# Clean-up of the fused attention and FFN kernel: the semaphore declarations and the layout of long statements on the SP, ACT, DVE and PE streams

A Trainium2 kernel in raw Bass, reviewed for correctness before it was run.

## The reference

~~~python
import numpy as np
import jax
import jax.numpy as jnp
def _softmax(x, axis=-1):
    return jax.nn.softmax(x, axis=axis)
def _gelu(x):
    return jax.nn.gelu(x, approximate=True)
def _silu(x):
    return jax.nn.silu(x)
def _sigmoid(x):
    return jax.nn.sigmoid(x)
def _layernorm(x, axis=-1, eps=1e-05):
    m = jnp.mean(x, axis=axis, keepdims=True)
    v = jnp.var(x, axis=axis, keepdims=True)
    return (x - m) / jnp.sqrt(v + eps)
def _scatter_add(tgt, idx, src, axis=0):
    return tgt.at[idx].add(src)
def _segment_sum(src, seg, n):
    return jax.ops.segment_sum(src, seg, n)
kernel_name = 'mk_prb_d1_jaxref_r8_41c45a'
def setup_inputs(seed: int=0):
    np.random.seed(seed)
    _w = jnp.asarray
    def _L0_attn_setup():
        import jax, jax.numpy as jnp
        import numpy as np
        D_MODEL = 128
        NUM_HEADS = 16
        HEAD_DIM = D_MODEL // NUM_HEADS
        BATCH = 64
        SEQ = 64
        def _rope(x):
            B, S, D = x.shape
            half = D // 2
            inv_freq = 1.0 / 10000.0 ** (jnp.arange(half, dtype=jnp.float32) / half)
            ang = jnp.arange(S, dtype=jnp.float32)[:, None] * inv_freq[None, :]
            cos, sin = (jnp.cos(ang), jnp.sin(ang))
            xe, xo = (x[..., 0::2], x[..., 1::2])
            out_e = xe * cos - xo * sin
            out_o = xe * sin + xo * cos
            return jnp.stack([out_e, out_o], axis=-1).reshape(B, S, D)
        key = jax.random.key(seed)
        ks = jax.random.split(key, 9)
        s = 1.0 / np.sqrt(D_MODEL)
        return {'x': jax.random.normal(ks[0], (BATCH, SEQ, D_MODEL), dtype=jnp.float32), 'Wq': jax.random.normal(ks[1], (D_MODEL, D_MODEL), dtype=jnp.float32) * s, 'bq': jax.random.normal(ks[2], (D_MODEL,), dtype=jnp.float32) * s, 'Wk': jax.random.normal(ks[3], (D_MODEL, D_MODEL), dtype=jnp.float32) * s, 'bk': jax.random.normal(ks[4], (D_MODEL,), dtype=jnp.float32) * s, 'Wv': jax.random.normal(ks[5], (D_MODEL, D_MODEL), dtype=jnp.float32) * s, 'bv': jax.random.normal(ks[6], (D_MODEL,), dtype=jnp.float32) * s, 'Wo': jax.random.normal(ks[7], (D_MODEL, D_MODEL), dtype=jnp.float32) * s, 'bo': jax.random.normal(ks[8], (D_MODEL,), dtype=jnp.float32) * s}
    _L0_attn_in = _L0_attn_setup()
    def _L0_ffn_setup():
        import jax, jax.numpy as jnp
        import numpy as np
        FP8_MAX = 448.0
        def quant_fp8(x):
            amax = jnp.max(jnp.abs(x)).astype(jnp.float32)
            scale = jnp.minimum(FP8_MAX / jnp.maximum(amax, 1e-12), FP8_MAX)
            x_fp8 = jnp.clip(x * scale, -FP8_MAX, FP8_MAX).astype(jnp.float8_e4m3fn)
            return (x_fp8, 1.0 / scale)
        key = jax.random.key(seed)
        k1, k2, k3 = jax.random.split(key, 3)
        B, S, IN, OUT = (4, 1024, 128, 128)
        input = jax.random.normal(k1, (B, S, IN), dtype=jnp.float32)
        bound = 1.0 / np.sqrt(IN)
        weight = jax.random.uniform(k2, (OUT, IN), dtype=jnp.float32, minval=-bound, maxval=bound)
        bias = jax.random.uniform(k3, (OUT,), dtype=jnp.float32, minval=-bound, maxval=bound)
        return {'input': input, 'weight': weight, 'bias': bias}
    _L0_ffn_in = _L0_ffn_setup()
    _d = {'L0_attn_x': _L0_attn_in['x'], 'L0_attn_Wq': _L0_attn_in['Wq'], 'L0_attn_bq': _L0_attn_in['bq'], 'L0_attn_Wk': _L0_attn_in['Wk'], 'L0_attn_bk': _L0_attn_in['bk'], 'L0_attn_Wv': _L0_attn_in['Wv'], 'L0_attn_bv': _L0_attn_in['bv'], 'L0_attn_Wo': _L0_attn_in['Wo'], 'L0_attn_bo': _L0_attn_in['bo'], 'L0_ffn_weight': _L0_ffn_in['weight'], 'L0_ffn_bias': _L0_ffn_in['bias']}
    _x0 = _d['L0_attn_x']
    _d['L0_attn_x'] = jax.random.normal(jax.random.fold_in(jax.random.key(seed), 1), (32, 256, 128), dtype=_x0.dtype)
    del _x0
    return _d
def reference(L0_attn_x, L0_attn_Wq, L0_attn_bq, L0_attn_Wk, L0_attn_bk, L0_attn_Wv, L0_attn_bv, L0_attn_Wo, L0_attn_bo, L0_ffn_weight, L0_ffn_bias):
    def _L0_attn_ref(x, Wq, bq, Wk, bk, Wv, bv, Wo, bo):
        import jax, jax.numpy as jnp
        import numpy as np
        D_MODEL = 128
        NUM_HEADS = 16
        HEAD_DIM = D_MODEL // NUM_HEADS
        BATCH = 64
        SEQ = 64
        def _rope(x):
            B, S, D = x.shape
            half = D // 2
            inv_freq = 1.0 / 10000.0 ** (jnp.arange(half, dtype=jnp.float32) / half)
            ang = jnp.arange(S, dtype=jnp.float32)[:, None] * inv_freq[None, :]
            cos, sin = (jnp.cos(ang), jnp.sin(ang))
            xe, xo = (x[..., 0::2], x[..., 1::2])
            out_e = xe * cos - xo * sin
            out_o = xe * sin + xo * cos
            return jnp.stack([out_e, out_o], axis=-1).reshape(B, S, D)
        B, S, D = x.shape
        q = _rope(x @ Wq.T + bq)
        k = _rope(x @ Wk.T + bk)
        v = x @ Wv.T + bv
        q = q.reshape(B, S, NUM_HEADS, HEAD_DIM).transpose(0, 2, 1, 3)
        k = k.reshape(B, S, NUM_HEADS, HEAD_DIM).transpose(0, 2, 1, 3)
        v = v.reshape(B, S, NUM_HEADS, HEAD_DIM).transpose(0, 2, 1, 3)
        scale = 1.0 / np.sqrt(HEAD_DIM)
        scores = jnp.einsum('bhqd,bhkd->bhqk', q, k) * scale
        attn = jax.nn.softmax(scores, axis=-1)
        vals = jnp.einsum('bhqk,bhkd->bhqd', attn, v)
        vals = vals.transpose(0, 2, 1, 3).reshape(B, S, D)
        return vals @ Wo.T + bo
    def _L0_ffn_ref(input, weight, bias):
        import jax, jax.numpy as jnp
        import numpy as np
        FP8_MAX = 448.0
        def quant_fp8(x):
            amax = jnp.max(jnp.abs(x)).astype(jnp.float32)
            scale = jnp.minimum(FP8_MAX / jnp.maximum(amax, 1e-12), FP8_MAX)
            x_fp8 = jnp.clip(x * scale, -FP8_MAX, FP8_MAX).astype(jnp.float8_e4m3fn)
            return (x_fp8, 1.0 / scale)
        prev_shape = input.shape
        x2d = input.reshape(-1, weight.shape[1])
        w_fp8, w_scale = quant_fp8(weight)
        x_fp8, x_scale = quant_fp8(x2d)
        acc = jnp.matmul(x_fp8.astype(jnp.float32), w_fp8.astype(jnp.float32).T)
        out2d = (acc * (x_scale * w_scale) + bias).astype(jnp.bfloat16)
        out = out2d.reshape(*prev_shape[:-1], weight.shape[0]).astype(input.dtype)
        return out
    x = L0_attn_x
    xn = _layernorm(x, axis=-1)
    x = x + _L0_attn_ref(xn, L0_attn_Wq, L0_attn_bq, L0_attn_Wk, L0_attn_bk, L0_attn_Wv, L0_attn_bv, L0_attn_Wo, L0_attn_bo) + _L0_ffn_ref(xn, L0_ffn_weight, L0_ffn_bias)
    return x
_drawn_inputs = setup_inputs
def setup_inputs(seed=0):
    import zlib
    import numpy as np
    out = dict(_drawn_inputs(seed))
    spreads = {}
    factors = {'L0_attn_bq': 6.245, 'L0_attn_bk': 8.0}
    for name, (base, spread) in spreads.items():
        noise = np.random.default_rng([zlib.crc32(name.encode()), seed]).standard_normal(out[name].shape)
        drawn = base * np.exp(spread * noise) if base else spread * noise
        out[name] = jnp.asarray(drawn.astype(out[name].dtype))
    for name, factor in factors.items():
        out[name] = (out[name] * factor).astype(out[name].dtype)
    return out
~~~

## The kernel before

This version passed the check below.

Parts that the change does not touch are left out, as marked.

~~~python
LOG={}
from contextlib import ExitStack
import concourse.bass as bass
from concourse import mybir
ALU = mybir.AluOpType
ACT = mybir.ActivationFunctionType
AX = mybir.AxisListType
F32 = mybir.dt.float32
F16 = mybir.dt.float16
BF16 = mybir.dt.bfloat16
I32 = mybir.dt.int32
P = 128
BATCH, SEQ, HEADS = 32, 256, 16
HEAD = P // HEADS
TILES = BATCH * SEQ // P
QUADS = HEADS // 4
SCALE = HEAD ** -0.5
EPS = 1e-5
FP8_MAX = 448.0
MAGIC = 1.5 * 2.0 ** 20
TINY = 2.0 ** -6
EXPONENT = 0x7F800000
LEAD = 5
UNROLL = 4
ROUNDS = BATCH // UNROLL
GROUP = 8
GROUPS = TILES // GROUP
GROUP_BUFS = 4
DVE_TILES, ACT_TILES = 2, 3
T_ID, T_COS, T_SIN, T_FLAG = 0, P, P + SEQ, P + 3 * SEQ
T_COLS = T_FLAG + 1
EVEN = {1: ("turn_heads", -2), 2: ("out", -2), 4: ("turn_maxima", 1), 5: ("turn_values", -1), 6: ("k", 4)}
ODD = {1: ("turn_heads", -2), 2: ("out", -2), 3: ("v", 1), 4: ("turn_maxima", 1), 5: ("turn_values", -1),
       6: ("q", 5)}
NORM_GROUPS = {(-4, 1): 2, (-4, 3): 3, (-4, 5): 4, (-4, 6): 5, (-4, 7): 6, (-3, 0): 7}
TURN_GROUPS = {(-4, 1): 1, (-4, 3): 2, (-4, 5): 3, (-4, 6): 4, (-4, 7): 5, (-3, 0): 6, (-2, 4): 7}
LARGEST_OF_GROUPS = {(-4, 1): 1, (-4, 3): 2, (-4, 5): 3, (-4, 6): 4, (-4, 7): 5, (-3, 0): 6, (-2, 6): 7}
FIRST_JOBS = {(-4, 3): ("q", 0), (-4, 5): ("k", 0), (-2, 5): ("q", 2), (-2, 6): ("k", 2), (-1, 0): ("v", 0),
# ... lines 39 to 52 left out
def attention_and_ffn(nc, tables, x, wq, bq, wk, bk, wv, bv, wo, bo, wf, bf, out):
# ... lines 54 to 88 left out
    with ExitStack() as ctx:
        def sbuf(name, shape, dt):
            return ctx.enter_context(nc.sbuf_tensor(name, shape, dt))
        def psum(name, shape, dt):
            return ctx.enter_context(nc.psum_tensor(name, shape, dt))
        def sem(name):
            return ctx.enter_context(nc.semaphore(name))
        scratch = [[nc.dram_tensor(f"scratch_{n}{r}", [P, 2, 4, SEQ], F16, kind="Internal").ap()
# ... lines 97 to 100 left out
        identb = sbuf("identb", [P, P], BF16)
        raw = sbuf("raw", [P, 5, P], F32)
        wo_order = sbuf("wo_order", [P, P], F32)
        wqT = sbuf("wqT", [P, P], F32)
# ... lines 105 to 107 left out
        w8 = sbuf("w8", [P, P], BF16)
        w8T = sbuf("w8T", [P, P], BF16)
        bias_rows = sbuf("bias_rows", [3, 4, P], F32)
        bias_cols = sbuf("bias_cols", [P, 3, 3], F32)
        bv_wide = sbuf("bv_wide", [P, P], F32)
        bo_rows = sbuf("bo_rows", [P, P], F32)
# ... lines 114 to 140 left out
        inverse = sbuf("inverse", [P, 32], F32)
        heads = sbuf("heads", [P, SEQ], F32)
        headsT = sbuf("headsT", [P, SEQ], F32)
        x8_scaled = sbuf("x8_scaled", [P, SEQ], F32)
        x8_clipped = sbuf("x8_clipped", [P, SEQ], F32)
        x8_magic = sbuf("x8_magic", [P, 2, SEQ], F32)
        x8_sum = sbuf("x8_sum", [P, SEQ], F32)
        x8 = sbuf("x8", [P, 2, SEQ], BF16)
        x_rows = sbuf("x_rows", [P, 2, 2, P], F32)
        x_bias = sbuf("x_bias", [P, 2, P], F32)
        ffn = sbuf("ffn", [P, 2, P], BF16)
        attn = sbuf("attn", [P, 2, P], F32)
        result = sbuf("result", [P, 2, 2, P], F32)
        ps_rows = [psum(f"ps_rows{r}", [P, 4, SEQ], F32) for r in range(2)]
        ps_cols = [psum(f"ps_cols{r}", [P, 2 * SEQ], F32) for r in range(2)]
        ps_values = psum("ps_values", [P, 2 * SEQ], F32)
        ps_side = psum("ps_side", [P, 2 * SEQ], F32)
        ps_side16 = ps_side[:].bitcast(F16)
        ps_sideb = ps_side[:].bitcast(BF16)
        setup_loaded = sem("setup_loaded")
        dve_step = sem("dve_step")
        stacks_cleared = sem("stacks_cleared")
        weight_largest = sem("weight_largest")
        biases_ready = sem("biases_ready")
        bias_cols_ready = sem("bias_cols_ready")
        stats_ready = sem("stats_ready")
        pool_filled = sem("pool_filled")
        biases_turned = sem("biases_turned")
        weights_turned = sem("weights_turned")
        weights_ready = sem("weights_ready")
        fill_stored = sem("fill_stored")
        weight_reduced = sem("weight_reduced")
        weight_step = sem("weight_step")
        scale_step = sem("scale_step")
        bias_summed = sem("bias_summed")
        rows_loaded = [sem(f"rows_loaded{r}") for r in range(GROUP_BUFS)]
        variance_ready = sem("variance_ready")
        root_ready = sem("root_ready")
        rstd_ready = sem("rstd_ready")
        normalised = sem("normalised")
        pool_normalised = sem("pool_normalised")
        act_normalised = sem("act_normalised")
        act_centred = sem("act_centred")
        group_largest = sem("group_largest")
        wide_ready = sem("wide_ready")
        group_turned = sem("group_turned")
        group_copied = sem("group_copied")
        largest_ready = sem("largest_ready")
        largest_reduced = sem("largest_reduced")
        sp_passed, pool_passed, dve_passed = sem("sp_passed"), sem("pool_passed"), sem("dve_passed")
        xc_loaded = [sem(f"xc_loaded{r}") for r in range(2)]
        side_written = sem("side_written")
        side_read = sem("side_read")
        products_ready = sem("products_ready")
        pool_rotated = sem("pool_rotated")
        high_cut = sem("high_cut")
        low_cut = sem("low_cut")
        parts_stored = [sem(f"parts_stored{c}") for c in "qk"]
        stack_loaded = [sem(f"stack_loaded{r}") for r in range(UNROLL)]
        shift_loaded = [[sem(f"shift_loaded{t}{r}") for r in range(2)] for t in range(QUADS)]
        rows_scored = sem("rows_scored")
        rows_reduced = sem("rows_reduced")
        cols_scored = sem("cols_scored")
        probs_ready = sem("probs_ready")
        values_summed = sem("values_summed")
        values_copied = sem("values_copied")
        sums_inverted = sem("sums_inverted")
        x8_scaled_ready = sem("x8_scaled_ready")
        x8_exponent_ready = sem("x8_exponent_ready")
        x8_clipped_ready = sem("x8_clipped_ready")
        x8_magic_ready = sem("x8_magic_ready")
        x8_sum_ready = sem("x8_sum_ready")
        x8_ready = sem("x8_ready")
        x_loaded = [sem(f"x_loaded{r}") for r in range(2)]
        x_bias_ready = sem("x_bias_ready")
        result_ready = sem("result_ready")
        stored = [sem(f"stored{r}") for r in range(2)]
        amax_w, amax_w_all, scale_w, inv_w = (small[:, i:i + 1] for i in range(4))
        amax_x, amax_x_all, scale_x, inv_x = (small[:, i:i + 1] for i in range(4, 8))
        unscale = small[:, 8:9]
        SETUP_LOADS = 11
        def even_first(ap):
            return ap.rearrange("p (i two) -> p two i", two=2)
        def turned_rows(r, half):
            return ps_cols[half][:] if r else ps_rows[1][:, 2 * half:2 * half + 2].rearrange("p a b -> p (a b)")
        block = ctx.enter_context(nc.Block())
        @block.sync
        def _(sp):
            def until_dma(semaphore, value):
                until(sp, semaphore, value)
                if not isinstance(value, int):
                    pass_wait(sp, sp_passed)
            sp.dma_start(table[:], tables).then_inc(setup_loaded, 16)
            for i, w in enumerate((wq, wk, wv, wo, wf)):
                sp.dma_start(raw[:, i, :], w).then_inc(setup_loaded, 16)
            for i, b in enumerate((bq, bk, bv)):
                sp.dma_start(bias_rows[i:i + 1, 0, :], b.rearrange("(one f) -> one f", one=1)).then_inc(setup_loaded, 16)
            sp.dma_start(bo_rows[:], bo.partition_broadcast(P)).then_inc(setup_loaded, 16)
            sp.dma_start(bf_rows[:], bf.partition_broadcast(P)).then_inc(setup_loaded, 16)
            until_dma(pool_filled, 5)
            for c in range(2):
                for r in range(2):
                    sp.dma_start(scratch[c][r][:, :, 3, :], fill[:, c, :].rearrange("p (two w) -> p two w", two=2))\
                      .then_inc(fill_stored, 16)
            until_dma(fill_stored, 64)
            def load_xc(it, k):
                if exists(it, k):
                    r = (k // 2) % 2
                    until_dma(group_copied, it + k // 4 + 1)
                    until_dma(side_written, side("v", it, k - 4))
                    src = xnT[:, bass.ds(batch(it, k) * SEQ, 2 * SEQ)]
                    sp.dma_start(xc[:, r, :], src).then_inc(xc_loaded[r], 16)
            def store_parts(c, it, k):
                if not exists(it, k):
                    return
                r = (k // 2) % 2
                pair = it * 2 + k // 2
                for b in range(2):
                    until_dma(stack_loaded[(k + b) % UNROLL], (it + (k - 4) // 4 + 1) * 80)
                until_dma(low_cut, pair * 2 + c + 1)
                one, two = (slice(0, 1), slice(1, 3)) if c == 0 else (slice(2, 3), slice(0, 2))
                sp.dma_start(scratch[c][r][:, :, one], parts[:, c, :, 0:1]).then_inc(parts_stored[c], 16)
                sp.dma_start(scratch[c][r][:, :, two], parts[:, c]).then_inc(parts_stored[c], 16)
            def load_stacks(it, k):
                if not exists(it, k):
                    return
                r, b, buf = (k // 2) % 2, k % 2, k % UNROLL
                pair = it * 2 + k // 2
                until_dma(cols_scored, (batch(it, k) - 3) * HEADS)
                until_dma(parts_stored[0], pair * 32 + 32)
                src = scratch[0][r].rearrange("(b t f) two c w -> b (f two c) t w", b=2, t=QUADS)
                sp.dma_start(q_stack[:, buf], src[b]).then_inc(stack_loaded[buf], 16)
                until_dma(parts_stored[1], pair * 32 + 32)
                src = scratch[1][r].rearrange("(b t f) two c w -> b (f two c) t w", b=2, t=QUADS)
                until_dma(stacks_cleared, 1)
                for j in range(4):
                    rows = slice(32 * j, 32 * j + 32)
                    sp.dma_start(k_stack[rows, buf, j:HEADS:4, :], src[b, rows])\
                      .then_inc(stack_loaded[buf], 16)
            def load_shift(it, k):
# ... lines 281 to 284 left out
                for t in range(QUADS):
                    sp.dma_start(q_stack[3:P:32, buf, t, :], max_rows[4 * t:4 * t + 4, k % 2, :])\
                      .then_inc(shift_loaded[t][k % 2], 16)
            def store_result(it, k):
                if exists(it, k):
                    until_dma(result_ready, batch(it, k) + 1)
                    dst = out[bass.ds(batch(it, k), 1)].rearrange("o (t p) d -> p (o t) d", p=P)
                    sp.dma_start(dst, result[:, k % 2]).then_inc(stored[k % 2], 16)
            def load_x(it, k):
                if exists(it, k):
                    until_dma(x_bias_ready, batch(it, k) - 1)
                    src = x[bass.ds(batch(it, k), 1)].rearrange("o (t p) d -> p (o t) d", p=P)
                    sp.dma_start(x_rows[:, k % 2], src).then_inc(x_loaded[k % 2], 16)
            def body(it):
                for k in range(0, UNROLL, 2):
# ... lines 300 to 312 left out
                    store_result(it, k - 2)
            rounds(sp, body)
            load_x(ROUNDS, -1)
            for k in (-3, -2, -1):
# ... lines 317 to 320 left out
        def _(pool):
# ... lines 322 to 337 left out
            normalise(0)
            until(pool, setup_loaded, 16 * SETUP_LOADS)
            g.memset(fill[:, 0, :], 0.0)
            g.memset(fill[:, 1, SEQ:2 * SEQ], 0.0)
            g.tensor_scalar(fill[:, 1, 0:SEQ], table[:, T_FLAG:T_FLAG + 1].to_broadcast([P, SEQ]), 1.0, None,
                            ALU.mult).then_inc(pool_filled, 1)
            until(pool, weight_largest, 1)
            g.partition_all_reduce(amax_w_all, amax_w, P, bass.bass_isa.ReduceOp.absmax).then_inc(weight_reduced, 1)
            for group in (1, 2, 3):
                normalise(group)
            def cut(c, it, k):
# ... lines 349 to 355 left out
                until(pool, parts_stored[c], (it * 2 + k // 2) * 32)
                pass_wait(pool, pool_passed)
                whole = rotated[:].rearrange("p (two w) -> p two w", two=2)
                g.tensor_scalar(parts[:, c, :, 0], whole, 1.0, None, ALU.mult).then_inc(high_cut, 1)
                until(pool, high_cut, done + 1)
                g.tensor_tensor(parts[:, c, :, 1], whole, parts[:, c, :, 0], ALU.subtract).then_inc(low_cut, 1)
            def add_bias(it, k):
                if exists(it, k):
# ... lines 364 to 366 left out
                    until(pool, side_read, side("out", it, k - 1))
                    bias = bo_rows[:].rearrange("p (one d) -> p one d", one=1).to_broadcast([P, 2, P])
                    g.tensor_tensor(x_bias[:], x_rows[:, k % 2], bias, ALU.add).then_inc(x_bias_ready, 1)
            def quantise(it, k):
# ... lines 371 to 374 left out
                until(pool, x8_exponent_ready, n)
                pass_wait(pool, pool_passed)
                g.tensor_scalar(x8_magic[:, 1, :], x8_magic[:, 0, :], TINY, MAGIC, ALU.max, ALU.mult)\
                 .then_inc(x8_magic_ready, 1)
                g.tensor_scalar(x8_clipped[:], x8_scaled[:], -FP8_MAX, None, ALU.max).then_inc(x8_clipped_ready, 1)
                until(pool, x8_magic_ready, n)
                until(pool, x8_clipped_ready, n)
                g.tensor_tensor(x8_sum[:], x8_clipped[:], x8_magic[:, 1, :], ALU.add).then_inc(x8_sum_ready, 1)
                until(pool, x8_sum_ready, n)
                until(pool, side_written, side("out", it, k - 2))
                g.tensor_tensor(x8[:, k % 2, :], x8_sum[:], x8_magic[:, 1, :], ALU.subtract).then_inc(x8_ready, 1)
            def finish(it, k):
                if exists(it, k):
# ... lines 388 to 410 left out
        def _(act):
# ... lines 412 to 449 left out
            until(act, weights_turned, 1)
            turned_weights = [ps_side[:, i * P:(i + 1) * P] for i in range(4)]
            for w, p in ((wqT, turned_weights[0]), (wkT, turned_weights[1])):
                nc.scalar.copy(w[:].rearrange("p (two i) -> p two i", two=2), even_first(p))
            nc.scalar.copy(wvT[:], turned_weights[2])
            nc.scalar.copy(woT[:], turned_weights[3]).then_inc(weights_ready, 1)
            take_root(1)
            normalise(1)
            copy_group(0)
            def exponential(it, k, h):
                if not exists(it, k):
                    return
                done = batch(it, k) * HEADS + h
                if h % 4 == 0:
                    until(act, values_summed, batch(it, k) * QUADS + h // 4 - 1)
                until(act, cols_scored, done + 1)
                nc.scalar.activation(probs[:, h % 8, :], ps_cols[h % 2][:], ACT.Exp, scale=SCALE)\
                  .then_inc(probs_ready, 1)
            def side_job(it, k, s):
                name, ahead = job(it, k, s)
                j = k + ahead
                if name not in ("q", "k", "v", "turn_maxima", "turn_heads") or not exists(it, j):
                    return
                until(act, side_written, side(name, it, j))
                if name in ("q", "k"):
                    c = int(name == "k")
                    until(act, pool_rotated, (it * 2 + j // 2) * 2 + c - 1)
                    for two in range(2):
                        cols = slice(two * SEQ, (two + 1) * SEQ)
                        ins = nc.scalar.activation(turned[:, c, 0, cols], ps_side[:, cols], ACT.Identity,
                                                   bias=bias_cols[:, two, c:c + 1])
                elif name == "turn_maxima":
                    ins = nc.scalar.copy(max_rows[:, j % 2, :], ps_side16[0:HEADS, 0:SEQ])
                elif name == "turn_heads":
                    until(act, side_written, side("out", it, j - 1))
                    ins = nc.scalar.copy(headsT[:], ps_side[:, 0:SEQ])
                else:
                    until(act, values_summed, (batch(it, j) - 2) * QUADS)
                    until(act, pool_filled, 5)
                    for b in range(2):
                        src = ps_side[:, b * SEQ:(b + 1) * SEQ].rearrange("p (a e j d) -> p a e j d", e=2, j=4, d=HEAD)
                        dst = v_pad[:, (j + b) % UNROLL].rearrange("p kt (g e j) c -> p (kt g) e j c", e=2, j=4)
                        for e in range(2):
                            ins = nc.scalar.copy(dst[:, :, e, :, 16 * e:16 * e + HEAD], src[:, :, e])
                ins.then_inc(side_read, 1)
            def copy_values(it, k):
                if exists(it, k):
                    until(act, values_summed, batch(it, k) * QUADS + QUADS)
                    until(act, side_written, side("turn_values", it, k - 1))
                    nc.scalar.copy(valuesT[:], ps_values[:]).then_inc(values_copied, 1)
            def act_batch(it, k):
                for s in range(8):
                    exponential(it, k, 2 * s)
                    exponential(it, k, 2 * s + 1)
                    if s == 1:
                        copy_values(it, k - 1)
                    if group := group_at(NORM_GROUPS, it, k, s):
                        take_root(group)
                        if GROUP_BUFS <= group + 2 < GROUPS:
                            load_group(group + 2)
                        normalise(group)
                    side_job(it, k, s)
                    if group := group_at(TURN_GROUPS, it, k, s):
                        copy_group(group)
            def body(it):
                for k in range(UNROLL):
                    act_batch(it, k)
            rounds(act, body)
            act_batch(ROUNDS, 0)
            act_batch(ROUNDS, 1)
        @block.vector
        def _(dve):
            v = nc.vector
            steps = [0]
            def step(ins):
# ... lines 525 to 546 left out
                v.tensor_scalar(minus_mean[:, r, :], moments[:, r, :, 0], -1.0, None, ALU.mult)
                v.tensor_scalar(spread[:, r, :], moments[:, r, :, 1], EPS, None, ALU.add).then_inc(variance_ready, 1)
                fill_in(0, 1, 2, 3)
                until(dve, root_ready, group + 1)
                begin(v.reciprocal(rstd[:, r, :], root[:, r, :]))
                fill_in(4)
                dve.wait_ge(dve_step, steps[0])
                begin(v.tensor_tensor(newton[:], rstd[:, r, :], rstd[:, r, :], ALU.mult))
                fill_in(5)
                dve.wait_ge(dve_step, steps[0])
                begin(v.tensor_tensor(newton[:], newton[:], spread[:, r, :], ALU.mult))
                fill_in(6)
                dve.wait_ge(dve_step, steps[0])
                begin(v.tensor_scalar(newton[:], newton[:], -0.5, 1.5, ALU.mult, ALU.add))
                dve.wait_ge(dve_step, steps[0])
                v.tensor_tensor(rstd[:, r, :], rstd[:, r, :], newton[:], ALU.mult).then_inc(rstd_ready, 1)
                fill_in(7)
                until(dve, rstd_ready, group + 1)
                until(dve, group_turned, group - 1)
                for i in range(DVE_TILES):
                    ins = v.tensor_scalar(xn[:, r, i, :], xg[:, group % GROUP_BUFS, i, :], moments[:, r, i, 0:1],
                                          rstd[:, r, i:i + 1], ALU.subtract, ALU.mult)
                ins.then_inc(normalised, 1)
            def group_max(group):
                until(dve, normalised, group + 1)
                until(dve, pool_normalised, group + 1)
                until(dve, act_normalised, group + 1)
                v.tensor_reduce(largest[:, group:group + 1], xn[:, group % 2].rearrange("p a b -> p (a b)"), AX.X,
                                ALU.max, apply_absolute_value=True).then_inc(group_largest, 1)
            v.memset(k_stack[:, 0:2].bitcast(F32), 0.0).then_inc(stacks_cleared, 1)
            until(dve, rows_loaded[0], 16)
            take_stats(0, range(GROUP))
            norm_group(0)
            until(dve, setup_loaded, 16 * SETUP_LOADS)
            v.tensor_reduce(amax_w, raw[:, 4, :], AX.X, ALU.max, apply_absolute_value=True).then_inc(weight_largest, 1)
            v.tensor_copy(ident16[:], ident)
            v.tensor_copy(identb[:], ident)
            def reorder(dst, src):
                for g in range(2):
                    to = dst[:, 64 * g:64 * g + 64].rearrange("p (j e d) -> p j e d", e=2, j=4)
                    v.tensor_copy(to, src[:, 64 * g:64 * g + 64].rearrange("p (e j d) -> p j e d", e=2, j=4))
            reorder(wo_order[:], raw[:, 3, :])
            reorder(bias_rows[:, 3, :], bias_rows[:, 0, :])
            for b in range(2):
                ins = v.tensor_copy(bias_rows[:, 1:3, b * P // 2:(b + 1) * P // 2], even_first(bias_rows[:, 0, :]))
            ins.then_inc(biases_ready, 1)
            until(dve, biases_turned, 1)
            v.tensor_copy(bias_cols[:], ps_side[:, 0:9].rearrange("p (a b) -> p a b", a=3)).then_inc(bias_cols_ready, 1)
            until(dve, bias_cols_ready, 1)
            v.tensor_copy(bv_wide[:], bias_cols[:, 2, 2:3].to_broadcast([P, P])).then_inc(wide_ready, 1)
            norm_group(1)
            group_max(0)
            def find_scale(i, amax_all, scale, inverse_scale):
                if i == 0:
                    return v.tensor_scalar(scale, amax_all, 1e-12, None, ALU.max)
                if i == 1:
                    return v.reciprocal(inverse_scale, scale)
                if i == 2:
                    return v.tensor_scalar(scale, inverse_scale, FP8_MAX, FP8_MAX, ALU.mult, ALU.min)
                return v.reciprocal(inverse_scale, scale)
            def quantise_weight(i):
                if i == 0:
                    until(dve, weight_reduced, 1)
                else:
                    until(dve, weight_step, i)
                y, m, t, z = (quant_w[:, column, :] for column in range(4))
                if i < 4:
                    ins = find_scale(i, amax_w_all, scale_w, inv_w)
                elif i == 4:
                    ins = v.tensor_scalar(y, raw[:, 4, :], scale_w, FP8_MAX, ALU.mult, ALU.min)
                elif i == 5:
                    ins = v.tensor_scalar(z, y, -FP8_MAX, None, ALU.max)
                elif i == 6:
                    ins = v.tensor_scalar(m.bitcast(I32), z.bitcast(I32), EXPONENT, None, ALU.bitwise_and)
                elif i == 7:
                    ins = v.tensor_scalar(t, m, TINY, MAGIC, ALU.max, ALU.mult)
                elif i == 8:
                    ins = v.tensor_tensor(y, z, t, ALU.add)
                else:
                    ins = v.tensor_tensor(w8[:], y, t, ALU.subtract)
                ins.then_inc(weight_step, 1)
            def scale_xn(i):
# ... lines 629 to 637 left out
            def find_largest():
                until(dve, group_largest, GROUPS)
                v.tensor_reduce(amax_x, largest[:], AX.X, ALU.max).then_inc(largest_ready, 1)
            def row_maxima(it, k, s):
                ka, u = k + 1 + (s + LEAD) // 8, (s + LEAD) % 8
# ... lines 643 to 648 left out
                v.tensor_reduce(maxima[:, ka % 2, u % 2, 4 * (u // 2):4 * (u // 2) + 4], ps_rows[u % 2][:],
                                AX.X, ALU.max, negate=True).then_inc(rows_reduced, 1)
            def side_job(it, k, s):
                name, ahead = job(it, k, s)
# ... lines 653 to 656 left out
                if name == "turn_values":
                    groups = ps_side[:].rearrange("p (h c) -> p h c", c=16)
                    v.reciprocal(inverse[:], groups[:, :, 8]).then_inc(sums_inverted, 1)
                    until(dve, sums_inverted, batch(it, j) + 1)
                    until(dve, side_written, side("turn_heads", it, j - 1))
                    factor = inverse[:].rearrange("p (h one) -> p h one", one=1).to_broadcast([P, 32, HEAD])
                    ins = v.tensor_tensor(heads[:].rearrange("p (h d) -> p h d", d=HEAD), groups[:, :, 0:HEAD],
                                          factor, ALU.mult)
                elif name == "weight8":
                    v.tensor_copy(w8T[:], ps_sideb[:, 0:P])
                    ins = v.tensor_tensor(bo_rows[:], bo_rows[:], ps_side[:, P:2 * P], ALU.add)
                else:
                    until(dve, scale_step, 5)
                    until(dve, result_ready, batch(it, j))
                    until(dve, x_bias_ready, batch(it, j) + 1)
                    bias = bf_rows[:].rearrange("p (one d) -> p one d", one=1).to_broadcast([P, 2, P])
                    both = ps_side[:].rearrange("p (a t d) -> p a t d", a=2, t=2)
                    v.scalar_tensor_tensor(ffn[:], both[:, 1], unscale, bias, ALU.mult, ALU.add)
                    ins = v.tensor_tensor(attn[:], both[:, 0], x_bias[:], ALU.add)
                ins.then_inc(side_read, 1)
            def multiply_waves(it, k, s):
# ... lines 678 to 685 left out
                v.tensor_tensor(turned[:, c, 1, :].rearrange("p (two w) -> p two w", two=2), q[:, ::-1],
                                table[:, T_SIN:T_SIN + 2 * SEQ].rearrange("p (two w) -> p two w", two=2), ALU.mult)
                cos = table[:, T_COS:T_COS + SEQ].rearrange("p (one w) -> p one w", one=1).to_broadcast([P, 2, SEQ])
                v.tensor_tensor(turned[:, c, 2, :].rearrange("p (two w) -> p two w", two=2), q, cos, ALU.mult)\
                 .then_inc(products_ready, 1)
# ... lines 691 to 724 left out
        def _(pe):
            mm = nc.tensor.matmul
            def turn_group(group):
                r = group % 2
# ... lines 729 to 737 left out
            for i in range(3):
                ins = nc.tensor.transpose(ps_side[:, 3 * i:3 * i + 3], bias_rows[:, i + 1, :], ident[0:3, 0:3])
            ins.then_inc(biases_turned, 1)
            until(pe, bias_cols_ready, 1)
            for i in range(3):
                nc.tensor.transpose(ps_side[:, i * P:(i + 1) * P], raw[:, i, :], ident)
            nc.tensor.transpose(ps_side[:, 3 * P:4 * P], wo_order[:], ident).then_inc(weights_turned, 1)
            turn_group(0)
            until(pe, weights_ready, 1)
            def score_rows(it, k, s):
# ... lines 748 to 750 left out
                done, buf = batch(it, ka) * 8 + u, ka % UNROLL
                t, half = u // 2, u % 2
                if u == 0:
                    until(pe, stack_loaded[buf], (it + ka // 4 + 1) * 80)
# ... lines 755 to 757 left out
                for a in range(2):
                    ins = mm(ps_rows[u % 2][:, 2 * a:2 * a + 2, :], q_stack[:, buf, t, half * P:(half + 1) * P],
                             k_stack[:, buf, 4 * t + 2 * a:4 * t + 2 * a + 2, :], start=True, stop=True)
                ins.then_inc(rows_scored, 1)
            def score_cols(it, k, s):
# ... lines 763 to 767 left out
                for h in (2 * s, 2 * s + 1):
                    done = batch(it, k) * HEADS + h
                    until(pe, probs_ready, done - 1)
                    for kt in range(2):
                        ins = mm(ps_cols[h % 2][:, kt * SEQ:(kt + 1) * SEQ], k_stack[:, buf, h, kt * P:(kt + 1) * P],
                                 q_stack[:, buf, h // 4, :], start=True, stop=True)
                    ins.then_inc(cols_scored, 1)
            def sum_values(it, k, s):
# ... lines 776 to 785 left out
                for j in range(4):
                    h = 4 * t + j
                    ins = mm(ps_values[32 * j:32 * j + 32, g * SEQ:(g + 1) * SEQ], v_pad[:, buf, kt, h, :],
                             probs[:, h % 8, kt * SEQ:(kt + 1) * SEQ],
                             start=(e == 0 and kt == 0), stop=(e == 1 and kt == 1))
                if kt == 1:
                    ins.then_inc(values_summed, 1)
            def side_job(it, k, s):
# ... lines 794 to 799 left out
                if name in ("q", "k"):
                    w = (wqT, wkT)[int(name == "k")]
                    until(pe, xc_loaded[r], (it + j // 4 + 1) * 16)
                    for two in range(2):
                        for b in range(2):
                            ins = mm(ps_side[b * P // 2:(b + 1) * P // 2, two * SEQ:(two + 1) * SEQ],
                                     w[:, two * P // 2:(two + 1) * P // 2], xc[:, r, b * SEQ:(b + 1) * SEQ],
                                     start=True, stop=True)
                elif name == "v":
                    until(pe, xc_loaded[r], (it + j // 4 + 1) * 16)
                    for i in range(4):
                        ins = mm(ps_side[:, i * P:(i + 1) * P], xc[:, r, i * P:(i + 1) * P], wvT[:],
                                 start=True, stop=True)
                elif name == "turn_maxima":
                    until(pe, rows_reduced, batch(it, j) * 8 + 8)
                    for half in range(2):
                        ins = nc.tensor.transpose(ps_side16[0:HEADS, half * P:(half + 1) * P],
                                                  maxima[:, j % 2, half, :], ident16[:])
                elif name == "turn_values":
                    until(pe, values_copied, batch(it, j) + 1)
                    for g in range(2):
                        for half in range(2):
                            to = (2 * half + g) * P
                            ins = nc.tensor.transpose(ps_side[:, to:to + P],
                                                      valuesT[:, g * SEQ + half * P:g * SEQ + (half + 1) * P], ident)
                elif name == "weight8":
                    until(pe, weight_step, 10)
                    nc.tensor.transpose(ps_sideb[:, 0:P], w8[:], identb[:])
                    until(pe, wide_ready, 1)
                    ins = mm(ps_side[:, P:2 * P], bv_wide[:], woT[:], start=True, stop=True)
                elif name == "turn_heads":
                    until(pe, side_read, side("turn_values", it, j))
                    for half in range(2):
                        ins = nc.tensor.transpose(ps_side[:, half * P:(half + 1) * P],
                                                  heads[:, half * P:(half + 1) * P], ident)
                else:
                    until(pe, side_read, side("turn_heads", it, j))
                    until(pe, x8_ready, batch(it, j) + 1)
                    for half in range(2):
                        mm(ps_side[:, half * P:(half + 1) * P], headsT[:, half * P:(half + 1) * P], woT[:],
                           start=True, stop=True)
                    for half in range(2):
                        ins = mm(ps_side[:, SEQ + half * P:SEQ + (half + 1) * P], x8[:, j % 2, half * P:(half + 1) * P],
                                 w8T[:], start=True, stop=True)
                ins.then_inc(side_written, 1)
            def pe_batch(it, k):
                for s in range(8):
                    score_rows(it, k, s)
                    score_cols(it, k, s)
                    sum_values(it, k, s)
                    side_job(it, k, s)
                    if group := group_at(TURN_GROUPS, it, k, s):
                        turn_group(group)
            def body(it):
                for k in range(UNROLL):
                    pe_batch(it, k)
            rounds(pe, body)
            pe_batch(ROUNDS, 0)
            pe_batch(ROUNDS, 1)
_INS = ["L0_attn_x", "L0_attn_Wq", "L0_attn_bq", "L0_attn_Wk", "L0_attn_bk", "L0_attn_Wv", "L0_attn_bv",
        "L0_attn_Wo", "L0_attn_bo", "L0_ffn_weight", "L0_ffn_bias"]
def constant_tables():
    import numpy as np
    half = P // 2
    steps = np.arange(half, dtype=np.float32) / np.float32(half)
    frequency = np.float32(1.0) / np.power(np.float32(10000.0), steps, dtype=np.float32)
    angle = np.arange(SEQ, dtype=np.float32)[None, :] * frequency[:, None]
    t = np.zeros((P, T_COLS), np.float32)
    t[:, T_ID:T_ID + P] = np.eye(P, dtype=np.float32)
    t[:, T_COS:T_COS + SEQ] = np.tile(np.cos(angle, dtype=np.float32), (2, 1))
    t[:, T_SIN:T_SIN + 2 * SEQ] = np.tile(np.sin(angle, dtype=np.float32), (2, 2))
    t[:, T_SIN:T_SIN + SEQ] *= np.float32(-1.0)
    t[0::HEAD // 2, T_FLAG] = 1.0
    return t
def kernel(**inputs):
    import numpy as np
    from concourse import bacc
    from concourse.bass_utils import run_bass_kernel_spmd
    nc = bacc.Bacc("TRN2", target_bir_lowering=False, num_devices=1)
    arrays = {"tables": constant_tables()}
    args = [nc.dram_tensor("tables", (P, T_COLS), F32, kind="ExternalInput").ap()]
    for name in _INS:
        a = np.ascontiguousarray(inputs[name])
        arrays[f"in_{name}"] = a
        args.append(nc.dram_tensor(f"in_{name}", a.shape, mybir.dt.from_np(a.dtype), kind="ExternalInput").ap())
    out = nc.dram_tensor("out", (BATCH, SEQ, P), F32, kind="ExternalOutput").ap()
# ... lines 886 to 889 left out
~~~

## The change

The change tidies the kernel without altering the program it emits. It drops two semaphore declarations, `bias_summed` and `dve_passed`, that no engine signals or waits on any more. It also breaks several over-long statements, with a continuation before `.then_inc`, by naming a slice first, or inside the argument list. Every DMA, copy, reduction and matmul is meant to keep its operands, order and semaphore increments.

~~~diff
--- before.py
+++ after.py
@@ -171,9 +171,8 @@
         fill_stored = sem("fill_stored")
         weight_reduced = sem("weight_reduced")
         weight_step = sem("weight_step")
         scale_step = sem("scale_step")
-        bias_summed = sem("bias_summed")
         rows_loaded = [sem(f"rows_loaded{r}") for r in range(GROUP_BUFS)]
         variance_ready = sem("variance_ready")
         root_ready = sem("root_ready")
         rstd_ready = sem("rstd_ready")
@@ -186,9 +185,9 @@
         group_turned = sem("group_turned")
         group_copied = sem("group_copied")
         largest_ready = sem("largest_ready")
         largest_reduced = sem("largest_reduced")
-        sp_passed, pool_passed, dve_passed = sem("sp_passed"), sem("pool_passed"), sem("dve_passed")
+        sp_passed, pool_passed = sem("sp_passed"), sem("pool_passed")
         xc_loaded = [sem(f"xc_loaded{r}") for r in range(2)]
         side_written = sem("side_written")
         side_read = sem("side_read")
         products_ready = sem("products_ready")
@@ -233,9 +232,10 @@
             sp.dma_start(table[:], tables).then_inc(setup_loaded, 16)
             for i, w in enumerate((wq, wk, wv, wo, wf)):
                 sp.dma_start(raw[:, i, :], w).then_inc(setup_loaded, 16)
             for i, b in enumerate((bq, bk, bv)):
-                sp.dma_start(bias_rows[i:i + 1, 0, :], b.rearrange("(one f) -> one f", one=1)).then_inc(setup_loaded, 16)
+                sp.dma_start(bias_rows[i:i + 1, 0, :], b.rearrange("(one f) -> one f", one=1))\
+                  .then_inc(setup_loaded, 16)
             sp.dma_start(bo_rows[:], bo.partition_broadcast(P)).then_inc(setup_loaded, 16)
             sp.dma_start(bf_rows[:], bf.partition_broadcast(P)).then_inc(setup_loaded, 16)
             until_dma(pool_filled, 5)
             for c in range(2):
@@ -486,9 +486,10 @@
                 else:
                     until(act, values_summed, (batch(it, j) - 2) * QUADS)
                     until(act, pool_filled, 5)
                     for b in range(2):
-                        src = ps_side[:, b * SEQ:(b + 1) * SEQ].rearrange("p (a e j d) -> p a e j d", e=2, j=4, d=HEAD)
+                        cols = slice(b * SEQ, (b + 1) * SEQ)
+                        src = ps_side[:, cols].rearrange("p (a e j d) -> p a e j d", e=2, j=4, d=HEAD)
                         dst = v_pad[:, (j + b) % UNROLL].rearrange("p kt (g e j) c -> p (kt g) e j c", e=2, j=4)
                         for e in range(2):
                             ins = nc.scalar.copy(dst[:, :, e, :, 16 * e:16 * e + HEAD], src[:, :, e])
                 ins.then_inc(side_read, 1)
@@ -577,9 +578,10 @@
             until(dve, rows_loaded[0], 16)
             take_stats(0, range(GROUP))
             norm_group(0)
             until(dve, setup_loaded, 16 * SETUP_LOADS)
-            v.tensor_reduce(amax_w, raw[:, 4, :], AX.X, ALU.max, apply_absolute_value=True).then_inc(weight_largest, 1)
+            v.tensor_reduce(amax_w, raw[:, 4, :], AX.X, ALU.max, apply_absolute_value=True)\
+             .then_inc(weight_largest, 1)
             v.tensor_copy(ident16[:], ident)
             v.tensor_copy(identb[:], ident)
             def reorder(dst, src):
                 for g in range(2):
@@ -590,9 +592,10 @@
             for b in range(2):
                 ins = v.tensor_copy(bias_rows[:, 1:3, b * P // 2:(b + 1) * P // 2], even_first(bias_rows[:, 0, :]))
             ins.then_inc(biases_ready, 1)
             until(dve, biases_turned, 1)
-            v.tensor_copy(bias_cols[:], ps_side[:, 0:9].rearrange("p (a b) -> p a b", a=3)).then_inc(bias_cols_ready, 1)
+            v.tensor_copy(bias_cols[:], ps_side[:, 0:9].rearrange("p (a b) -> p a b", a=3))\
+             .then_inc(bias_cols_ready, 1)
             until(dve, bias_cols_ready, 1)
             v.tensor_copy(bv_wide[:], bias_cols[:, 2, 2:3].to_broadcast([P, P])).then_inc(wide_ready, 1)
             norm_group(1)
             group_max(0)
@@ -838,10 +841,10 @@
                     for half in range(2):
                         mm(ps_side[:, half * P:(half + 1) * P], headsT[:, half * P:(half + 1) * P], woT[:],
                            start=True, stop=True)
                     for half in range(2):
-                        ins = mm(ps_side[:, SEQ + half * P:SEQ + (half + 1) * P], x8[:, j % 2, half * P:(half + 1) * P],
-                                 w8T[:], start=True, stop=True)
+                        ins = mm(ps_side[:, SEQ + half * P:SEQ + (half + 1) * P],
+                                 x8[:, j % 2, half * P:(half + 1) * P], w8T[:], start=True, stop=True)
                 ins.then_inc(side_written, 1)
             def pe_batch(it, k):
                 for s in range(8):
                     score_rows(it, k, s)
~~~

## The check

The check is the build for the chip, then a run in the instruction-level simulator with its race detector on. The run must end, and the outputs must be finite and agree with the reference within bounds. The ways it can end:

A. it passes
B. a data race: two accesses to the same memory (SBUF, PSUM or DRAM) that nothing orders, a PSUM bank conflict among them
C. a semaphore race: a wait that different increments can meet, or an increment or clear that is not ordered with a wait and can change what the wait sees
D. deadlock or hang: instructions wait on each other for ever, whether the build finds the cycle, the simulator stops, or the run times out
E. NaN or inf turns up in an output or on the way
F. wrong values: finite, but they differ from the reference by more than the check allows
G. a read of memory that was never written or still holds another tile's data, or an access out of bounds
H. the build refuses the kernel: no space, an operand or instruction that the hardware rules do not allow, or a check of the builder such as low-precision accumulation
I. the chip stops the program with an error

## The review, before the run

The new version must emit the same instruction streams as the old one, which passed. The question is whether any edit alters an instruction, an increment, a wait or a name that is still needed.

**Removed semaphores (highest risk).**
- `bias_summed` and `dve_passed` are no longer bound. A remaining use would stop kernel construction with a NameError.
- The shown `pass_wait` calls use only `sp_passed` (in `until_dma`) and `pool_passed` (in `cut` and `quantise`). No shown DVE code names `dve_passed`.
- `bias_summed` would naturally order the `weight8` update of `bo_rows` before Pool reads it in `add_bias`. That update is `ins = v.tensor_tensor(bo_rows[:], bo_rows[:], ps_side[:, P:2 * P], ALU.add)`, and its signal is `ins.then_inc(side_read, 1)`.
- Pool waits with `until(pool, side_read, side("out", it, k - 1))` before `g.tensor_tensor(x_bias[:], ...)`. So `side_read` carries that edge and `bias_summed` does not.
- If only a wait on `bias_summed` existed, the old kernel would have hung. If only an increment existed, it would sit in an omitted line. The visible producers of `bo_rows` are the setup DMA and `weight8`, and neither uses it.
- The omitted DVE ranges inside `scale_xn`, `row_maxima`, `multiply_waves` and the tail cannot be read. This is the place that deserves the least trust.

**Semaphore numbering.**
- The declarations come to 77 semaphores before and 75 after, under the 256 on the core, of which some are reserved.
- Later semaphores may take other indices. The shown waits and increments go through the Python objects, so producer and consumer move together.

**Setup loads on SP.**
- The bias load still ends in `.then_inc(setup_loaded, 16)`, now after a backslash and inside the same loop body.
- The count is 1 table + 5 weights + 3 biases + 2 broadcast rows = 11. This matches `SETUP_LOADS = 11`, and waiters need 176.

**Value copy on ACT.**
- `cols = slice(b * SEQ, (b + 1) * SEQ)` gives 0:256 and 256:512, the same columns as before.
- The rearrange is unchanged: 256 = a·e·j·d with e=2, j=4, d=8, so a=4.
- `cols` is also assigned in the q/k branch of the same function. The branches are exclusive and each assigns before use. No closure captures it.
- `ins` is still the last copy of the two loops, followed by one `side_read` increment.

**DVE reduction of the weight maximum.** It has the same operands and `apply_absolute_value=True`. One `weight_largest` increment still meets Pool's `until(pool, weight_largest, 1)`.

**DVE copy of `bias_cols`.** It has the same nine PSUM columns viewed as 3×3 and one `bias_cols_ready` increment. DVE waits for 1 before the `bv_wide` copy. PE waits for 1 before the weight transposes overwrite `ps_side`.

**PE output matmuls.**
- Only the argument list is wrapped. Destinations are columns 256:384 and 384:512, the stationary operand is the same `x8` half, the moving operand is `w8T`, and `start`/`stop` are unchanged.
- `ins` remains the second FFN matmul, so `side_written` fires after both.

**Memory.**
- PSUM per partition is 2×4 KiB for `ps_rows`, 2×2 KiB for `ps_cols`, and 2 KiB each for `ps_values` and `ps_side`. That fills 16 KiB, as before.
- No SBUF or DRAM tensor is added, resized or reordered, so bank assignment, buffer reuse and first writes are unaffected.

**Races, deadlock and numerics.**
- No shown wait threshold, increment or engine order moves, in setup or in any round.
- dtypes, quantisation constants, softmax and rotation tables are untouched.

The only open suspicion is a surviving reference in omitted lines. The shown code has a complete chain without either name, and the edit reads as removal of dead declarations.

Chances: A 96%, B 0.5%, C 0.5%, D 0.5%, E 0.2%, F 0.4%, G 0.2%, H 1.5%, I 0.2%.

Forecast: A.

## The result

The version passed the check.

## Which parts matter

Each of these was run through the same check:

- the change without its part at lines 190 to 190 (from `sp_passed, pool_passed, dve_passed = sem("sp_passed"), sem("pool_passe`) of the kernel before: passed the check
- the change without its part at lines 237 to 237 (from `sp.dma_start(bias_rows[i:i + 1, 0, :], b.rearrange("(one f) -> one f",`) of the kernel before: passed the check
- the change without its part at lines 594 to 843 (from `v.tensor_copy(bias_cols[:], ps_side[:, 0:9].rearrange("p (a b) -> p a `) of the kernel before: passed the check

## Why

The change leaves every shown instruction, operand, wait and increment as it was. The version before passed, and so did this one. Three runs each left one part out, and they passed too, so none of those parts is needed for the pass.

**Dropped semaphores.** A leftover use of `bias_summed` or `dve_passed` would raise a NameError while the kernel is built. The pass shows that no executed line still names either one.

The shown `pass_wait` calls use `sp_passed` and `pool_passed`. The run that kept `dve_passed` also passed, so its presence makes no difference to the result. No run restored `bias_summed` alone (not run), but the full version passes without it.

The buffer that `bias_summed` might seem to guard is `bo_rows`. DVE adds to it in the `weight8` job and signals with `ins.then_inc(side_read, 1)`. Pool reads it in `add_bias` after `until(pool, side_read, side("out", it, k - 1))`. That wait is on the same counter, and the race detector raised nothing. The body of `side` is not printed, so its exact values are not counted here.

**Setup loads.** There is one table, five weights, three biases and two broadcast rows. Eleven loads of 16 make 176, which equals `16 * SETUP_LOADS`. The wrapped bias load keeps `.then_inc(setup_loaded, 16)` inside its loop. Losing that increment would leave only 128 of the 176 that Pool and DVE wait for (not run).

**`bias_cols` copy.** Its single `bias_cols_ready` increment serves two shown waits. One is DVE's own, before `bv_wide`. The other is PE's `until(pe, bias_cols_ready, 1)`, before the weight transposes overwrite the same columns of `ps_side`. Losing the increment would stop both engines (not run). Losing PE's wait would let the transposes race the copy (not run).

**Weight maximum.** The wrapped reduction still raises `weight_largest` once, and Pool waits for 1 before `partition_all_reduce`.

**Value copy on ACT.** `cols = slice(b * SEQ, (b + 1) * SEQ)` is set inside the loop over `b`, giving 0:256 and 256:512 as before. If it were held at one value of `b` for both passes, the two `v_pad` slots of the pair would get the same batch's columns, and the values would be wrong (not run). The name also occurs in the `q`/`k` branch, but the branches exclude each other and each assigns before use.

**Output matmuls.** Only the argument list is wrapped. `ins` is still the second FFN matmul, so `side_written` rises after both.

**Left open.** The `bias_cols` wrap and the output-matmul wrap, within lines 594 to 843, were left out together, not one by one. The reduction, the ACT slice and `bias_summed` have no run of their own. Whether either dropped semaphore was ever used in an earlier form is not shown.

## On a chip

The change alters no shown operand, wait value or increment, though later semaphores may take other indices, so the code shown adds no other question for a chip run. The kernel as a whole was only simulated: nothing shown tells how its hand-placed waits behave under real engine and DMA timing.

## The review in hindsight

The forecast was right. The deciding step was to treat the edit as a claim of identical output and test it statement by statement. Each wrapped call was checked for its operands and its `.then_inc`, and the two dropped names were searched for among the shown uses.

The numbers hold on recount: 77 semaphores before and 75 after, 11 setup loads for 176, and 16 KiB of PSUM per partition. The review also picked out a buffer where a missing `bias_summed` could have mattered, `bo_rows`, and named a wait that stands before its read.

One sentence is firmer than its basis: "So `side_read` carries that edge and `bias_summed` does not." The lines shown establish that both engines use `side_read`. They do not establish that `side("out", it, k - 1)` counts past the `weight8` increment, because `side` and part of the job table are not printed. The firmer ground was already at hand: the earlier version had passed, and no shown line waited on `bias_summed`.

## What to carry to other kernels

In a clean-up of a kernel with hand-placed semaphores, check that each removed name has no remaining use, and ask which buffer it could have ordered and what orders that buffer now. For each re-wrapped statement, check that the increment is still attached to the same instruction and runs the same number of times. When a slice moves into a variable, check that it is set inside the loop whose index it uses.
